# A change to a kernel

A Trainium2 kernel in raw Bass. Each change is traced through the code before it is run; then its result is given, and at the end why.

## The inputs

From the reference program:

~~~python
kernel_name = 'mk_conv_preact_d1_conv_nchw128_r2_c775bd'
_drawn_inputs = setup_inputs
def setup_inputs(seed: int=0):
    np.random.seed(seed)
    _w = jnp.asarray
    def _rec_inputs():
        import jax
        import jax.numpy as jnp
        _gk = jax.random.key(seed)
        x = -0.0002091 + 1 * jax.random.normal(jax.random.fold_in(_gk, 1), (32, 64, 56, 56), jnp.float32)
        return x
    x = _rec_inputs()
    def _L0_conv_setup():
        import jax, jax.numpy as jnp
        import numpy as np
        from jax import lax
        BN_EPS = 1e-05
        W_BITS = 8
        def quantize_weight(w, bits):
            qmax = 2.0 ** (bits - 1) - 1.0
            scale = jnp.max(jnp.abs(w)) / qmax
            wq = jnp.round(w / scale) * scale
            return w + lax.stop_gradient(wq - w)
        def conv3x3(x, w, b):
            y = lax.conv_general_dilated(x, w, window_strides=(1, 1), padding=((1, 1), (1, 1)), dimension_numbers=('NCHW', 'OIHW', 'NCHW'))
            return y + b[None, :, None, None]
        def batchnorm(x, gamma, beta):
            mu = jnp.mean(x, axis=(0, 2, 3), keepdims=True)
            var = jnp.var(x, axis=(0, 2, 3), keepdims=True)
            xhat = (x - mu) * lax.rsqrt(var + BN_EPS)
            return gamma[None, :, None, None] * xhat + beta[None, :, None, None]
        key = jax.random.key(seed)
        ks = jax.random.split(key, 5)
        N, C, H, W = (32, 64, 56, 56)
        x = jax.random.normal(ks[0], (N, C, H, W), dtype=jnp.float32)
        w1 = jax.random.normal(ks[1], (C, C, 3, 3), dtype=jnp.float32) * 0.05
        b1 = jax.random.normal(ks[2], (C,), dtype=jnp.float32) * 0.01
        w2 = jax.random.normal(ks[3], (C, C, 3, 3), dtype=jnp.float32) * 0.05
        b2 = jax.random.normal(ks[4], (C,), dtype=jnp.float32) * 0.01
        return {'x': x, 'w1': w1, 'b1': b1, 'gamma1': jnp.ones((C,), jnp.float32), 'beta1': jnp.zeros((C,), jnp.float32), 'w2': w2, 'b2': b2, 'gamma2': jnp.ones((C,), jnp.float32), 'beta2': jnp.zeros((C,), jnp.float32)}
    _L0_conv_all = _L0_conv_setup()
    _L0_conv_in = {k: v for k, v in _L0_conv_all.items() if k in ('w1', 'b1', 'gamma1', 'beta1', 'w2', 'b2', 'gamma2', 'beta2')}
    del _L0_conv_all
    return {'x': x, 'L0_conv_w1': _L0_conv_in['w1'], 'L0_conv_b1': _L0_conv_in['b1'], 'L0_conv_gamma1': _L0_conv_in['gamma1'], 'L0_conv_beta1': _L0_conv_in['beta1'], 'L0_conv_w2': _L0_conv_in['w2'], 'L0_conv_b2': _L0_conv_in['b2'], 'L0_conv_gamma2': _L0_conv_in['gamma2'], 'L0_conv_beta2': _L0_conv_in['beta2']}
def setup_inputs(seed=0):
    import zlib
    import numpy as np
    out = dict(_drawn_inputs(seed))
    spreads = {'L0_conv_gamma1': (1.0, 0.2),
     'L0_conv_beta1': (0.0, 0.1),
     'L0_conv_gamma2': (1.0, 0.2),
     'L0_conv_beta2': (0.0, 0.1)}
    factors = {}
    for name, (base, spread) in spreads.items():
        noise = np.random.default_rng([zlib.crc32(name.encode()), seed]).standard_normal(out[name].shape)
        drawn = base * np.exp(spread * noise) if base else spread * noise
        out[name] = jnp.asarray(drawn.astype(out[name].dtype))
    for name, factor in factors.items():
        out[name] = (out[name] * factor).astype(out[name].dtype)
    return out
~~~

## The kernel

This version passes the check below. Parts that the changes do not touch are left out, as marked.

~~~python
from contextlib import ExitStack
import concourse.bass as bass
from concourse import mybir
F32 = mybir.dt.float32
F16 = mybir.dt.float16
BF16 = mybir.dt.bfloat16
U32 = mybir.dt.uint32
ALU = mybir.AluOpType
ACT = mybir.ActivationFunctionType
AX = mybir.AxisListType
P = 128
GN_EPS = 1e-5
# ... lines 13 to 18 left out
def conv_block_kernel(nc, x, w1, b1, g1, be1, w2, b2, g2, be2, out):
    NIMG, C, H, W = x.shape
    assert C == 64 and H == 56 and W == 56 and NIMG == 32
    NP = NIMG // 2
    PIX = H * W
    J = H // 2
    KB = J + 1
    AREA = 2 * KB * W
    RB = 7
    CH = RB * W
    NQ = J // RB
    NT = C * 9
    RES = 13
# ... lines 32 to 38 stand in the diff
    PAIR2 = [*range(SPILL, NP), *range(SPILL)]
    SLOT2 = [t + SPILL if t < RES - SPILL else t - (RES - SPILL) for t in range(NP)]
    PAIR3 = [*PAIR2[SPILL:2 * SPILL], PAIR2[NP - 1], *PAIR2[2 * SPILL:NP - 1], *PAIR2[:SPILL]]
    SLOT3 = [*SLOT2[SPILL:2 * SPILL], None, *SLOT2[2 * SPILL:NP - 1], *SLOT2[SPILL:2 * SPILL]]
    FREE = SLOT2[NP - 1]
    IN_PSUM = SPILL
    CUTS = [[0, CH, 2 * CH, 4 * CH, 6 * CH, PIX], [0, 4 * CH, PIX]] + [[0, PIX]] * (NP - 2)
    PARTS = [NQ + 1 if u == IN_PSUM else len(CUTS[u]) - 1 for u in range(NP)]
# ... lines 47 to 61 stand in the diff
        def psum(name, shape, dt):
            return ctx.enter_context(nc.psum_tensor(name, shape, dt))
        def sem(name):
            return ctx.enter_context(nc.semaphore(name))
        y1_spill = nc.dram_tensor("y1_spill", [SPILL, P, AREA], F32, kind="Internal").ap()
        y2_spill = nc.dram_tensor("y2_spill", [SPILL, P, PIX], F32, kind="Internal").ap()
        slots = sb("slots", [P, RES, AREA], F32)
# ... lines 69 to 76 left out
        wraw = [part(NT)[0:C], part(NT)[0:C]]
        wq = [part(NT // 2).bitcast(BF16)[0:C].rearrange("o (t i) -> o t i", t=9) for _ in range(2)]
        identf = part(C)[0:C]
        identb = part(C // 2).bitcast(BF16)[0:C]
        wabsb = part(P)[0:C]
        par_rows = part(P)[0:32]
# ... lines 83 to 85 left out
        eye = part(32)
# ... lines 87 to 89 left out
        ytotal = part(2)
# ... lines 91 to 93 left out
        bn_avg = sb("bn_avg", [P, P], F32)
# ... lines 95 to 113 left out
        bn_mv = sb("bn_mv", [P, 2], F32)
        bn_acc = [sb(f"bn_acc{n}", [P, 2], F32) for n in (1, 2)]
# ... lines 116 to 119 left out
        stat_ps = psum("stat_ps", [P, 512], F32)
        wt_ps = psum("wt_ps", [P, 2 * 512], BF16)
        weights_loaded = [sem(f"weights_loaded{n}") for n in (1, 2)]
        params_loaded = sem("params_loaded")
# ... lines 124 to 128 left out
        params_spread = sem("params_spread")
        params_ready = sem("params_ready")
        absmax_ready = sem("absmax_ready")
        absmax_spread = sem("absmax_spread")
        qscale_ready = sem("qscale_ready")
        inverse_ready = sem("inverse_ready")
        rounded = sem("rounded")
        quantised = sem("quantised")
# ... lines 137 to 143 stand in the diff
        gn_swapped = sem("gn_swapped")
        gn_var_ready = sem("gn_var_ready")
        gn_sd_ready = sem("gn_sd_ready")
        gn_chain = sem("gn_chain")
        gn_pool = sem("gn_pool")
        gn_scale_ready = sem("gn_scale_ready")
        gn_coef_ready = sem("gn_coef_ready")
        act_ready = sem("act_ready")
        direct_act = [sem(f"direct_act{n}") for n in (1, 2)]
        hi_ready = [sem(f"hi_ready{n}") for n in (1, 2)]
        lo_ready = [sem(f"lo_ready{n}") for n in (1, 2)]
        round_done = [sem(f"round_done{n}") for n in (1, 2)]
        evacuated = [sem(f"evacuated{n}") for n in (1, 2)]
        bn_seen = [sem(f"bn_seen{n}") for n in (1, 2)]
# ... lines 158 to 161 left out
        bn_sums = [sem(f"bn_sums{n}") for n in (1, 2)]
        bn_combined = [sem(f"bn_combined{n}") for n in (1, 2)]
# ... lines 164 to 168 left out
        y1_spilled = [sem(f"y1_spilled{n}") for n in range(SPILL)]
        y1_loaded = [sem(f"y1_loaded{n}") for n in range(SPILL)]
        y2_spilled = [sem(f"y2_spilled{n}") for n in range(SPILL)]
        y2_loaded = [sem(f"y2_loaded{n}") for n in range(SPILL)]
# ... lines 173 to 178 left out
        first_stored = [sem(f"first_stored{n}") for n in range(SPILL + 1)]
        out_stored = sem("out_stored")
        A1, B1, A2 = bn_w[:, 0, 8:9], bn_w[:, 0, 9:10], bn_w[:, 1, 8:9]
        def pair_view(t, i):
            return t[2 * i:2 * i + 2].rearrange("n c h w -> (n c) (h w)")
        def piece(ap, ph, j):
            flat = lambda a: a.rearrange("p s r w -> p s (r w)")
            if ph == 0:
                v = ap[:, 0:2 * (J - 1) * W].rearrange("p (s r w) -> p s r w", s=2, w=W)
# ... lines 188 to 194 stand in the diff
        def slot_of(ph, t):
            return slots[:, (t % RES) if ph == 0 else SLOT2[t]]
        def hi_of(t):
            return split[:, t % 2, 0]
        def lo_of(t):
            return split[:, t % 2, 1]
        def round_rows(slot, ph, q):
            if ph == 0:
                v = slot.rearrange("p (s m) -> p s m", s=2)[:, :, W:]
            else:
                v = slot[:, 0:PIX].rearrange("p (s m) -> p s m", s=2)
            return v[:, :, q * CH:(q + 1) * CH]
        x3_buffers = [slots[:, FREE, 0:PIX], *(
            split[:, k].rearrange("p h a -> p (h a)").bitcast(F32)[:, 0:PIX] for k in range(2)), xa[:, 0:PIX]]
        spread_ps = stat_ps[:, 0:C]
        params_ps = stat_ps[:, C:C + 6]
        combined_ps = stat_ps[:, CH + 8:CH + 10]
# ... lines 212 to 215 left out
        def part_of(ap, u, k):
# ... lines 217 to 219 left out
            if k < NQ - 1:
                return halves[:, :, k * CH:(k + 1) * CH]
            return halves[:, k - (NQ - 1), (NQ - 1) * CH:NQ * CH]
        def sums_of(u, k):
            if u != IN_PSUM:
                return part_of(slots[:, SLOT3[u], 0:PIX], u, k)
            if k < NQ - 1:
                return conv_ps[:, BUF[k], :, 0:CH]
            return bank_of(1, NP - 1, NQ - 1, k - (NQ - 1))[:, 0:CH]
# ... lines 229 to 242 stand in the diff
                sp.wait_ge(evacuated[0], NQ * (t + 1))
                if t >= 1:
# ... lines 245 to 250 stand in the diff
                    sp.dma_start(y1_spill[n], slots[:, n]).then_inc(y1_spilled[n], 16)
                if t - 1 in SPILL_AT:
                    n = SPILL_AT.index(t - 1)
                    sp.wait_ge(y1_spilled[n], 16)
                    sp.dma_start(slots[:, n, 0:PIX], pair_view(x, RES + n)).then_inc(x_loaded[RES + n], 16)
            for t in range(SPILL):
                sp.wait_ge(evacuated[1], NQ * (t + 1))
                sp.dma_start(y2_spill[t], slots[:, SLOT2[t], 0:PIX]).then_inc(y2_spilled[t], 16)
            for t in range(SPILL):
                sp.wait_ge(evacuated[1], NQ * (t + SPILL + 1))
                sp.wait_ge(bn_seen[1], NQ * (t + 1))
                sp.wait_ge(y2_spilled[t], 16)
                sp.dma_start(slots[:, SLOT2[NP - SPILL + t]], y1_spill[t]).then_inc(y1_loaded[t], 16)
            sp.wait_ge(evacuated[1], NQ * (2 * SPILL + 1))
            sp.wait_ge(lo_ready[1], NQ)
            sp.dma_start(x3_buffers[3], pair_view(x, PAIR3[3])).then_inc(x3_loaded[3], 16)
            sp.wait_ge(lo_ready[1], NQ * NP)
            sp.dma_start(x3_buffers[0], pair_view(x, PAIR3[0])).then_inc(x3_loaded[0], 16)
            sp.wait_ge(round_done[1], NQ * (NP - 1))
            sp.dma_start(x3_buffers[1], pair_view(x, PAIR3[1])).then_inc(x3_loaded[1], 16)
            sp.wait_ge(round_done[1], NQ * NP)
            sp.dma_start(x3_buffers[2], pair_view(x, PAIR3[2])).then_inc(x3_loaded[2], 16)
            for u in range(NP):
                dst = pair_view(out, PAIR3[u])
                src = x3_buffers[3] if u == IN_PSUM else slots[:, SLOT3[u], 0:PIX]
                for k in range(PARTS[u]):
                    sp.wait_ge(out_ready, FIRST[u] + k + 1)
# ... lines 278 to 285 stand in the diff
        @block.gpsimd
        def _(pool):
            def evacuation_scale(n):
                pool.wait_ge(qscale_ready, n + 1)
                nc.gpsimd.tensor_scalar(evac_scale[:, n:n + 1], qscale[:, n:n + 1],
                                        1.0 / (GN_SCALE, BN_SCALE)[n], None, ALU.mult).then_inc(evac_scale_ready, 1)
                pool.wait_ge(evac_scale_ready, n + 1)
            nc.gpsimd.memset(identf, 0.0).then_inc(consts_set, 1)
# ... lines 294 to 297 left out
            nc.gpsimd.memset(bn_avg[:, :], 0.0).then_inc(consts_set, 1)
            nc.gpsimd.memset(neg_round, -ROUND).then_inc(consts_set, 1)
            nc.gpsimd.memset(pos_round, ROUND).then_inc(consts_set, 1)
            pool.wait_ge(consts_set, 7)
            evacuation_scale(0)
            pool.wait_ge(eye_made, 1)
            for a in range(4):
# ... lines 305 to 311 stand in the diff
            for t in range(NJ, NP):
                m = t % 2
                base = STEPS * (t - NJ)
                tmp = lambda c: gn_tmp[:, m, c:c + 1]
                pool.wait_ge(gn_swapped, t + 1)
                nc.gpsimd.tensor_tensor(tmp(0), gn_mv[:, m, 0:1], gn_swap[:, m, 0:1], ALU.subtract).then_inc(gn_pool, 1)
                nc.gpsimd.tensor_tensor(gn_sum[:, m, :], gn_mv[:, m, :], gn_swap[:, m, :], ALU.add).then_inc(gn_pool, 1)
                pool.wait_ge(gn_pool, base + 1)
                nc.gpsimd.tensor_scalar(tmp(1), tmp(0), tmp(0), 0.5, ALU.mult, ALU.mult).then_inc(gn_pool, 1)
                pool.wait_ge(gn_pool, base + 3)
                nc.gpsimd.tensor_scalar(tmp(2), gn_sum[:, m, 1:2], tmp(1), 2 * GN_EPS, ALU.add, ALU.add).then_inc(gn_pool, 1)
# ... lines 323 to 325 left out
                nc.gpsimd.tensor_scalar(tmp(4), tmp(3), tmp(3), tmp(2), ALU.mult, ALU.mult).then_inc(gn_pool, 1)
                pool.wait_ge(gn_pool, base + 6)
                nc.gpsimd.tensor_scalar(tmp(5), tmp(4), -0.5 * GN_GAIN, 1.5 * GN_GAIN, ALU.mult, ALU.add).then_inc(gn_pool, 1)
                pool.wait_ge(gn_pool, base + 7)
                nc.gpsimd.tensor_tensor(gn_s_all[:, t:t + 1], tmp(5), tmp(3), ALU.mult).then_inc(gn_scale_ready, 1)
                pool.wait_ge(gn_scale_ready, t - NJ + 1)
                nc.gpsimd.tensor_scalar(gn_b_all[:, t:t + 1], gn_s_all[:, t:t + 1], gn_sum[:, m, 0:1], -0.5, ALU.mult,
                                        ALU.mult).then_inc(gn_coef_ready, 1)
            evacuation_scale(1)
        @block.scalar
        def _(sc):
            sc.dma_start(wraw[0], w1.rearrange("o i a b -> o (i a b)")).then_inc(weights_loaded[0], 16)
            for r, v in enumerate((b1, g1, be1, b2, g2, be2)):
                sc.dma_start(par_rows[r:r + 1].rearrange("r (h c) -> r h c", h=2),
                             v.rearrange("(r c) -> r c", r=1).unsqueeze(1).to_broadcast([1, 2, C])).then_inc(params_loaded, 16)
            sc.dma_start(wraw[1], w2.rearrange("o i a b -> o (i a b)")).then_inc(weights_loaded[1], 16)
            def affine(ph, t):
                if ph == 0:
                    return ACT.Identity, gn_b_all[:, t:t + 1], gn_s_all[:, t:t + 1]
                return ACT.Relu, B1, A1
            def wait_source(ph, t):
                if ph == 0:
                    sc.wait_ge(gn_coef_ready, t + 1)
                elif t >= NP - SPILL:
                    sc.wait_ge(y1_loaded[t - (NP - SPILL)], 16)
                else:
                    sc.wait_ge(halo_done, 32 * (PAIR2[t] + 1))
            def hi_whole(ph, t):
                func, bias, scale = affine(ph, t)
                wait_source(ph, t)
                nc.scalar.activation(whole(hi_of(t), ph), whole(slot_of(ph, t), ph), func, bias=bias,
                                     scale=scale).then_inc(hi_ready[ph], NQ)
            def hi_piece(ph, t, j):
                func, bias, scale = affine(ph, t)
                if j == 0:
                    wait_source(ph, t)
                for h, a in zip(piece(hi_of(t), ph, j), piece(slot_of(ph, t), ph, j)):
                    ins = nc.scalar.activation(h, a, func, bias=bias, scale=scale)
                ins.then_inc(hi_ready[ph], 1)
            def hi_and_act(t, j):
                hi_piece(0, t, j)
                func, bias, scale = affine(0, t)
# ... lines 368 to 373 stand in the diff
                    if t == 0:
                        sc.wait_ge(hi_ready[1], NQ)
                        sc.wait_ge(direct_act[1], NQ)
                    else:
                        sc.wait_ge(lo_ready[1], 2 * NQ)
                dst = round_rows(slot_of(ph, t), ph, q)
                src, bias, scale = conv_ps[:, BUF[q], :, 0:CH], par[:, 3 * ph:3 * ph + 1], evac_scale[:, ph:ph + 1]
                total = None
                if ph == 0 and (t, q) in SUMMED:
                    n = SUMMED.index((t, q))
                    total = ysums[:, 0, n:n + 1]
                if (ph, t, q) == (0, NP - 1, NQ - 1):
                    nc.scalar.activation(dst[:, 1], src[:, 1], ACT.Identity, bias=bias, scale=scale).then_inc(half_taken, 1)
                    sc.wait_ge(half_seen, 1)
                    dst, src = dst[:, 0], src[:, 0]
                nc.scalar.activation(dst, src, ACT.Identity, bias=bias, scale=scale, accum_out=total).then_inc(evacuated[ph], 1)
            def sum_squares(t, q):
                if (t, q) in SUMMED:
                    n = SUMMED.index((t, q))
                    if n >= 2:
                        sc.wait_ge(squared, n - 1)
                    nc.scalar.activation(squares[n % 2], conv_ps[:, BUF[q], :, 0:CH], ACT.Square, bias=par[:, 0:1],
                                         scale=evac_scale[:, 0:1], accum_out=ysums[:, 1, n:n + 1]).then_inc(squared, 1)
            def weight_round(n):
# ... lines 398 to 406 stand in the diff
                nc.scalar.activation(gn_sd[:, :], gn_tmp[:, t % 2, 2:3], ACT.Sqrt).then_inc(gn_sd_ready, 1)
# ... lines 408 to 415 stand in the diff
            hi_and_act(0, 1)
            hi_and_act(0, 2)
            sc.wait_ge(params_ready, 1)
            sc.wait_ge(evac_scale_ready, 1)
            evacuate(0, 0, 0)
            hi_and_act(0, 3)
            evacuate(0, 0, 1)
            gn_sqrt(1)
            evacuate(0, 0, 2)
            hi_piece(0, 1, 0)
            evacuate(0, 0, 3)
            hi_and_act(1, 1)
            evacuate(0, 1, 0)
# ... lines 429 to 464 stand in the diff
            def bn_sqrt(ph):
                sc.wait_ge(bn_var_ready[ph], 1)
                nc.scalar.activation(bn_sd[:, ph:ph + 1], bn_w[:, ph, 3:4], ACT.Sqrt, scale=-1.0).then_inc(bn_sd_ready[ph], 1)
            bn_sqrt(0)
            sc.wait_ge(bn_coef_ready[0], 1)
            sc.wait_ge(evac_scale_ready, 2)
            for j in range(4):
                hi_piece(1, 0, j)
            evacuate(1, 0, 0)
            hi_piece(1, 1, 0)
            evacuate(1, 0, 1)
            hi_piece(1, 1, 1)
            hi_piece(1, 1, 2)
            evacuate(1, 0, 2)
# ... lines 479 to 486 left out
            sc.wait_ge(skip_coef, 3)
            for u in range(NP):
                if u >= 6:
                    if u - 4 == IN_PSUM:
                        sc.wait_ge(first_stored[IN_PSUM], 16 * PARTS[IN_PSUM])
                    else:
                        sc.wait_ge(out_ready, FIRST[u - 3])
                    sc.dma_start(x3_buffers[u % 4], pair_view(x, PAIR3[u])).then_inc(x3_loaded[u % 4], 16)
                if u >= NP - SPILL:
                    sc.wait_ge(y2_loaded[u - (NP - SPILL)], 16)
                bias, scale = skip_b[:, PAIR3[u]:PAIR3[u] + 1], A2
                if u == IN_PSUM:
                    sc.wait_ge(last_affine, 1)
                    bias, scale = bn_w[:, 1, 11:12], bn_w[:, 1, 10:11]
                for k in range(PARTS[u]):
                    y = sums_of(u, k)
                    nc.scalar.activation(y, y, ACT.Identity, bias=bias, scale=scale).then_inc(u_ready, 1)
        @block.vector
        def _(dve):
            def chain(semaphore):
                n = 0
                def step(ins):
                    nonlocal n
                    n += 1
                    ins.then_inc(semaphore, 1)
                    dve.wait_ge(semaphore, n)
# ... lines 513 to 515 left out
            def make_identities():
# ... lines 517 to 520 left out
                nc.vector.tensor_tensor(eye, idxt, idx, ALU.is_equal).then_inc(eye_made, 1)
# ... lines 522 to 525 left out
                nc.vector.tensor_copy(identb, identf).then_inc(ident_made, 1)
            def weight_absmax(n):
# ... lines 528 to 530 left out
                nc.vector.tensor_scalar(wabsb, ones[0:C, :], wabs[0:C, n:n + 1], None, ALU.mult).then_inc(absmax_ready, 1)
            def weight_scale(n):
                dve.wait_ge(absmax_spread, n + 1)
                setup_step(nc.vector.tensor_reduce(wstat[:, n:n + 1], spread_ps, AX.X, ALU.max))
                nc.vector.tensor_scalar(qscale[:, n:n + 1], wstat[:, n:n + 1], 1.0 / QMAX, None, ALU.mult).then_inc(qscale_ready, 1)
                dve.wait_ge(qscale_ready, n + 1)
                nc.vector.reciprocal(wstat[:, n + 2:n + 3], qscale[:, n:n + 1]).then_inc(inverse_ready, 1)
            def power_of_two():
# ... lines 539 to 544 left out
                setup_step(nc.vector.tensor_scalar(pow2[:, 1:2], pabs[:, 0:1], BN_SCALE, None, ALU.mult))
                setup_step(nc.vector.tensor_scalar(bn_affine[:, 0, 0:1], par[:, 1:2], 0.5, pow2[:, 1:2], ALU.mult, ALU.mult))
                setup_step(nc.vector.tensor_scalar(bn_affine[:, 0, 1:2], par[:, 2:3], pow2[:, 1:2], None, ALU.mult))
                setup_step(nc.vector.tensor_scalar(bn_affine[:, 1, 0:1], par[:, 4:5], 0.5, None, ALU.mult))
# ... lines 549 to 552 left out
            def conv2_matrix():
                dve.wait_ge(transposed, 2)
                nc.vector.tensor_scalar(wmat[1][:, :, :].rearrange("p t o -> p (t o)"), wt_ps[:, 0:NT], pow2[:, 0:1], None,
                                        ALU.mult).then_inc(wmat_ready, 1)
            def gn_stats(t, first=0, stop=NGN):
# ... lines 558 to 569 stand in the diff
            def gn_aggregate(t):
                m = t % 2
                dve.wait_ge(gn_tuples, t + 1)
                if t >= 2:
                    dve.wait_ge(gn_coef_ready, t - 1)
                nc.vector.bn_aggr(gn_mv[:, m, :], gn_tup[:, m].rearrange("p a b -> p (a b)")).then_inc(gn_aggregated, 1)
                dve.wait_ge(gn_aggregated, t + 1)
                nc.vector.stream_shuffle(gn_swap[:, m, :], gn_mv[:, m, :], [n ^ 1 for n in range(32)]).then_inc(gn_swapped, 1)
            def gn_variance(t):
# ... lines 579 to 581 left out
                nc.vector.tensor_tensor(gn_sum[:, m, :], gn_mv[:, m, :], gn_swap[:, m, :], ALU.add)
                gn_step(nc.vector.tensor_tensor(tmp(0), gn_mv[:, m, 0:1], gn_swap[:, m, 0:1], ALU.subtract))
                gn_step(nc.vector.tensor_scalar(tmp(1), tmp(0), tmp(0), 0.5, ALU.mult, ALU.mult))
                nc.vector.tensor_scalar(tmp(2), gn_sum[:, m, 1:2], tmp(1), 2 * GN_EPS, ALU.add, ALU.add).then_inc(gn_var_ready, 1)
            def gn_coefficients(t):
# ... lines 587 to 593 left out
                nc.vector.tensor_scalar(gn_b_all[:, t:t + 1], gn_s_all[:, t:t + 1], gn_sum[:, m, 0:1], -0.5, ALU.mult,
                                        ALU.mult).then_inc(gn_coef_ready, 1)
# ... lines 596 to 598 left out
            def area_of(ph, t, j):
                if apart(ph, t, j):
                    return slots[:, RES - 1] if ph == 0 else xa
                return slot_of(ph, t)
            def act(ph, t, j=None):
                scale, bias = (gn_s_all[:, t:t + 1], gn_b_all[:, t:t + 1]) if ph == 0 else (A1, B1)
                views = lambda ap: [whole(ap, ph)] if j is None else piece(ap, ph, j)
# ... lines 606 to 608 left out
                    dve.wait_ge(gn_coef_ready, t + 1)
                for a, s in zip(views(area_of(ph, t, j)), views(slot_of(ph, t))):
                    ins = nc.vector.tensor_scalar(a, s, scale, bias, ALU.mult, ALU.add)
                ins.then_inc(direct_act[ph], 1)
                acted[ph] += 1
# ... lines 614 to 621 stand in the diff
                    if ph == 0:
                        ins = nc.vector.tensor_tensor(l, a, h, ALU.subtract)
                    else:
                        ins = nc.vector.scalar_tensor_tensor(out=l, in0=a, scalar=0.0, in1=h, op0=ALU.max, op1=ALU.subtract)
                ins.then_inc(lo_ready[ph], NQ if j is None else 1)
            def act_and_lo(ph, t, j=None):
                act(ph, t, j)
                lo(ph, t, j)
            bn_steps = [chain(s) for s in bn_step]
            taken = [0, 0]
            def bn_stats(ph, *rounds):
                for t, q in rounds:
# ... lines 634 to 636 left out
                    first = BN_GROUPS[ph][g - 1] if g else 0
                    if n == first and g:
                        dve.wait_ge(bn_sums[ph], g)
                    last = (ph, t, q) == (0, NP - 1, NQ - 1)
                    raw = last or (ph, t) == (1, NP - 1)
                    if raw:
                        dve.wait_ge(round_done[ph], NQ * t + q + 1)
                        dve.wait_ge(evac_scale_ready, ph + 1)
                        rows = [bank_of(ph, t, q, s)[:, 0:CH] for s in range(2)]
                    else:
                        dve.wait_ge(evacuated[ph], NQ * t + q + 1)
                        rows = [round_rows(slot_of(ph, t), ph, q)[:, s] for s in range(2)]
                    for s in range(2):
                        if last and s == 1:
                            ins.then_inc(half_seen, 1)
                            dve.wait_ge(half_taken, 1)
                        ins = nc.vector.bn_stats(bn_tup[:, 2 * (n - first) + s, :], rows[s])
                    ins.then_inc(bn_seen[ph], 1)
                    taken[ph] += 1
                    if n + 1 == BN_GROUPS[ph][g]:
                        bn_accumulate(ph, first, n + 1, raw)
            def bn_accumulate(ph, first, stop, raw):
                step = bn_steps[ph]
                mean, second = bn_mv[:, 0:1], bn_mv[:, 1:2]
                dve.wait_ge(bn_seen[ph], stop)
                step(nc.vector.bn_aggr(bn_mv[:, :], bn_tup[:, 0:2 * (stop - first), :].rearrange("p a b -> p (a b)")))
                if raw:
# ... lines 664 to 671 stand in the diff
                step = bn_steps[0]
# ... lines 673 to 679 stand in the diff
                v = lambda c: bn_w[:, ph, c:c + 1]
                mean, neg_mean, neg_var, root = v(0), v(4), v(3), v(5)
                half_gamma, beta = bn_affine[:, ph, 0:1], bn_affine[:, ph, 1:2]
                dve.wait_ge(bn_combined[ph], 1)
                step(nc.vector.tensor_copy(bn_w[:, ph, 0:2], combined_ps))
                step(nc.vector.scalar_tensor_tensor(out=v(2), in0=mean, scalar=mean, in1=v(1), op0=ALU.mult, op1=ALU.subtract))
                nc.vector.tensor_scalar(neg_var, v(2), 0.0, BN_EPS, ALU.min, ALU.subtract).then_inc(bn_var_ready[ph], 1)
                step(nc.vector.tensor_scalar(neg_mean, mean, -1.0, None, ALU.mult))
                dve.wait_ge(bn_sd_ready[ph], 1)
                step(nc.vector.reciprocal(root, bn_sd[:, ph:ph + 1]))
                nc.vector.tensor_tensor(v(7), root, half_gamma, ALU.mult)
                step(nc.vector.scalar_tensor_tensor(out=v(6), in0=root, scalar=root, in1=neg_var, op0=ALU.mult, op1=ALU.mult))
                step(nc.vector.scalar_tensor_tensor(out=v(8), in0=v(6), scalar=3.0, in1=v(7), op0=ALU.add, op1=ALU.mult))
                shift = nc.vector.scalar_tensor_tensor(out=v(9), in0=v(8), scalar=neg_mean, in1=beta, op0=ALU.mult, op1=ALU.add)
                if ph == 0:
                    shift.then_inc(bn_coef_ready[0], 1)
                else:
                    nc.vector.tensor_scalar(v(10), v(8), evac_scale[:, 1:2], None, ALU.mult)
                    step(shift)
                    nc.vector.tensor_scalar(skip_b[:, :], gn_b_all[:, :], v(9), None, ALU.add).then_inc(skip_coef, 1)
                    dve.wait_ge(skip_coef, 3)
                    i = PAIR3[IN_PSUM]
                    nc.vector.tensor_scalar(v(11), v(8), par[:, 3:4], skip_b[:, i:i + 1], ALU.mult, ALU.add).then_inc(last_affine, 1)
            def skip_coefficients():
                nc.vector.tensor_scalar(skip_s[:, :], gn_s_all[:, :], 1.0 / GN_SCALE, None, ALU.mult).then_inc(skip_coef, 1)
                nc.vector.tensor_scalar(gn_b_all[:, :], gn_b_all[:, :], 1.0 / GN_SCALE, None, ALU.mult).then_inc(skip_coef, 1)
# ... lines 706 to 714 left out
            gn_aggregate(0)
# ... lines 716 to 719 left out
            lo(0, 0, 0)
            gn_stats(1, 0, 3)
            lo(0, 0, 1)
            gn_stats(1, 3, 5)
            lo(0, 0, 2)
            gn_stats(1, 5, NGN)
            gn_aggregate(1)
            gn_variance(1)
# ... lines 728 to 762 stand in the diff
                    weight_absmax(1)
                if t == NP - 3:
                    weight_scale(1)
                    power_of_two()
                if t == NP - 1:
# ... lines 768 to 771 left out
                else:
                    bn_stats(0, *BN_PLAN.get(t, ()))
                if t + 1 < NP:
                    act_and_lo(0, t + 1)
# ... lines 776 to 801 left out
            for u in range(NP):
                i = PAIR3[u]
                dve.wait_ge(x3_loaded[u % 4], XCOUNT[u])
                for k in range(PARTS[u]):
# ... lines 806 to 808 left out
                    nc.vector.scalar_tensor_tensor(out=y, in0=xs, scalar=skip_s[:, i:i + 1], in1=y, op0=ALU.mult,
                                                   op1=ALU.add).then_inc(sum_ready, 1)
                    dve.wait_ge(sum_ready, FIRST[u] + k + 1)
                    nc.vector.scalar_tensor_tensor(out=dst, in0=y, scalar=0.0, in1=xs, op0=ALU.max, op1=ALU.add).then_inc(out_ready, 1)
        @block.tensor
        def _(pe):
            def keep_warm(n, count):
                for _ in range(count):
                    nc.tensor.matmul(conv_ps[:, 0, 0, 0:CH], wmat[n][:, 0:2, :].rearrange("p t o -> p (t o)"),
                                     wmat[n][:, :, :].rearrange("p t o -> p (t o)")[:, 0:CH], start=True, stop=True)
            def spread_absmax(n):
# ... lines 820 to 827 stand in the diff
            TAPS = ((1, 1), (1, 0), (1, 2), (0, 1), (0, 0), (0, 2), (2, 1), (2, 0), (2, 2))
            def one_tile(ph, t, n, part, q, a, b, last):
                ky, kx = TAPS[n]
                src = part[C * a:C * a + C, t % 2]
                bank = bank_of(ph, t, q, a)[C * b:C * b + C, 0:CH].rearrange("p (r w) -> p r w", w=W)
                w0, w1 = max(0, 1 - kx), min(W, W + 1 - kx)
# ... lines 834 to 837 left out
                if ph == 0:
                    rows = src[:, 0:PIX].rearrange("p (r w) -> p r w", w=W)
                    top = J * b + RB * q + ky - 1
                else:
                    rows = src.rearrange("p (s r w) -> p s r w", s=2, w=W)[:, b]
# ... lines 843 to 849 left out
            def conv(ph, t, pieced=False, after=None):
                for q in range(NQ):
                    if q == 3 and (ph, t) == (1, NP - 1):
                        pe.wait_ge(bn_combined[0], 1)
# ... lines 854 to 858 left out
                    if ph == 0 and earlier in SUMMED:
                        pe.wait_ge(squared, SUMMED.index(earlier) + 1)
                    for part, ready in ((hi_all, hi_ready), (lo_all, lo_ready)):
# ... lines 862 to 868 left out
                                    mm = one_tile(ph, t, n, part, q, a, b, n == 8 and part is lo_all)
                    mm.then_inc(round_done[ph], 1)
                    if after and q in after:
                        after[q]()
            pe.wait_ge(ident_made, 1)
# ... lines 874 to 883 stand in the diff
            for t in range(NPC, NP - 4):
                conv(0, t)
            conv(0, NP - 4, False, {2: lambda: spread_absmax(1)})
            conv(0, NP - 3)
            conv(0, NP - 2, False, {2: lambda: weight_transposes(1)})
# ... lines 889 to 896 stand in the diff
            keep_warm(1, 16)
            bn_combine(0)
            keep_warm(1, 18)
            pe.wait_ge(evacuated[0], NQ * NP)
# ... lines 901 to 923 left out
~~~

## The check

Each version is built for the chip and then run in the instruction-level simulator with its race detector on. The run must end, and the outputs must be finite and agree with the reference within bounds. A version can fail by a data race, a semaphore race, a deadlock, NaN or inf, wrong values, a read of memory that it has not written, or a refusal by the build. The simulator fills memory that was never written with NaN and refuses most reads of bytes that still belong to an earlier tile.

## Change 1, to the kernel above

~~~diff
--- before.py
+++ after.py
@@ -32,7 +32,7 @@
     SPILL = NP - RES
     LEAD = 2
     NJ = 2
-    NPC = 4
+    NPC = 5
     BUF = (0, 1, 2, 1)
     GN_CHUNK = 8 * W
     NGN = PIX // GN_CHUNK
@@ -47,15 +47,16 @@
     FIRST = [sum(PARTS[:u]) for u in range(NP + 1)]
     XPARTS = [PARTS[u - 4] if 4 <= u < 6 else 1 for u in range(NP)]
     XCOUNT = [16 * sum(XPARTS[u % 4:u + 1:4]) for u in range(NP)]
-    ACT_MADE = [(t, j) for t in range(3) for j in range(1, 4)]
-    SUMMED = [(t, q) for t in range(4, 13) for q in (1, 0, 2, 3)] + [(13, 0), (13, 2), (14, 0), (14, 2), (15, 0)]
+    ACT_MADE = [*((t, j) for t in range(3) for j in range(1, 4)), (4, None)]
+    SUMMED = [(4, 0), (4, 2), (4, 3)] + [(t, q) for t in range(5, 13) for q in (1, 0, 2, 3)] + [(13, 0), (13, 2), (14, 0), (14, 2), (15, 0)]
     BN_PLAN = {4: [(0, 0)], 5: [(0, 1), (0, 2)], 6: [(0, 3), (1, 0)], 7: [(1, 1), (1, 2)], 8: [(1, 3), (2, 0)],
                9: [(2, 1), (2, 2)], 10: [(2, 3), (3, 0)], 11: [(3, 1), (3, 2)], 12: [(3, 3)],
-               14: [(13, 1), (13, 3), (14, 1)], 15: [(14, 3), (15, 1), (15, 2), (15, 3)]}
+               14: [(4, 1), (13, 1), (13, 3), (14, 1)], 15: [(14, 3), (15, 1), (15, 2), (15, 3)]}
     BN_ORDER = [[r for t in sorted(BN_PLAN) for r in BN_PLAN[t]], [(t, q) for t in range(NP) for q in range(NQ)]]
-    BN_GROUPS = ((16, 22, 23), (16, 32, 48, 60, 63, 64))
+    BN_GROUPS = ((16, 23, 24), (16, 32, 48, 60, 63, 64))
     assert sorted([*SUMMED, *BN_ORDER[0]]) == BN_ORDER[1]
     SPILL_AT = (6, 8, 10)
+    LOAD_BEHIND = {0: (5,), 1: (6,), 2: (7, 8), 3: (9, 10), 4: (11,), 5: (12,)}
     with ExitStack() as ctx:
         def sb(name, shape, dt):
             return ctx.enter_context(nc.sbuf_tensor(name, shape, dt))
@@ -137,7 +138,7 @@
         transposed = sem("transposed")
         wmat_ready = sem("wmat_ready")
         evac_scale_ready = sem("evac_scale_ready")
-        x0_loaded = [sem(f"x0_loaded{n}") for n in range(4)]
+        x0_loaded = [sem(f"x0_loaded{n}") for n in range(NGN)]
         x_loaded = [None, *[sem(f"x_loaded{t}") for t in range(1, NP)]]
         gn_tuples = sem("gn_tuples")
         gn_aggregated = sem("gn_aggregated")
@@ -188,7 +189,7 @@
                 first, stop = ((0, 10), (10, 17), (17, 24), (24, J - 1))[j]
                 return [flat(v[:, :, first:stop])] + ([ap[:, 2 * (J - 1) * W:PIX]] if j == 3 else [])
             v = ap.rearrange("p (s r w) -> p s r w", s=2, w=W)
-            first, stop = ((0, 10), (10, 17), (17, 24), (24, KB))[j]
+            first, stop = ((0, 9), (9, 16), (16, 23), (23, KB))[j]
             return [flat(v[:, :, first:stop])]
         def whole(ap, ph):
             return ap[:, 0:PIX] if ph == 0 else ap
@@ -229,14 +230,17 @@
         block = ctx.enter_context(nc.Block())
         @block.sync
         def _(sp):
-            rows = 16 * W
-            for n in range(4):
-                stop = min(PIX, (n + 1) * rows)
-                sp.dma_start(slots[:, 0, n * rows:stop], pair_view(x, 0)[:, n * rows:stop]).then_inc(x0_loaded[n], 16)
-            for t in range(1, RES - 1):
-                sp.dma_start(slots[:, t, 0:PIX], pair_view(x, t)).then_inc(x_loaded[t], 16)
-            sp.wait_ge(lo_ready[0], NQ + 1)
-            sp.dma_start(slots[:, RES - 1, 0:PIX], pair_view(x, RES - 1)).then_inc(x_loaded[RES - 1], 16)
+            for n in range(NGN):
+                cols = slice(n * GN_CHUNK, (n + 1) * GN_CHUNK)
+                sp.dma_start(slots[:, 0, cols], pair_view(x, 0)[:, cols]).then_inc(x0_loaded[n], 16)
+            def load_in_quarters(t):
+                n = PIX // 4
+                for k in range(4):
+                    sp.dma_start(slots[:, t, k * n:(k + 1) * n], pair_view(x, t)[:, k * n:(k + 1) * n]).then_inc(x_loaded[t], 16)
+            for t in range(1, 4):
+                load_in_quarters(t)
+            sp.wait_ge(round_done[0], 1)
+            load_in_quarters(4)
             for t in range(NP):
                 s = t % RES
                 v = slots[:, s].rearrange("p (s r w) -> p s r w", s=2, w=W)
@@ -245,6 +249,10 @@
                     sp.wait_ge(halo_done, 32 * t)
                 sp.dma_start(v[C:P, :, 0, :], v[0:C, :, J, :]).then_inc(halo_done, 16)
                 sp.dma_start(v[0:C, :, 0, :], v[C:P, :, 1, :]).then_inc(halo_done, 16)
+                for later in LOAD_BEHIND.get(t, ()):
+                    if later == RES - 1:
+                        sp.wait_ge(lo_ready[0], NQ + 1)
+                    load_in_quarters(later)
                 if t in SPILL_AT:
                     n = SPILL_AT.index(t)
                     sp.wait_ge(bn_seen[0], BN_ORDER[0].index((n, NQ - 1)) + 1)
@@ -278,8 +286,8 @@
                     sp.dma_start(part_of(dst, u, k), part_of(src, u, k)).then_inc(first_stored[u] if u <= SPILL else out_stored, 16)
                     if u < 2:
                         sp.dma_start(part_of(x3_buffers[u], u, k), part_of(pair_view(x, PAIR3[u + 4]), u, k)).then_inc(x3_loaded[u], 16)
-                if SPILL < u <= 2 * SPILL:
-                    n = u - SPILL - 1
+                if 1 <= u <= SPILL:
+                    n = u - 1
                     sp.wait_ge(first_stored[n], 16 * PARTS[n])
                     sp.dma_start(slots[:, SLOT3[n], 0:PIX], y2_spill[n]).then_inc(y2_loaded[n], 16)
             sp.wait_ge(out_stored, 16 * (NP - 1 - SPILL))
@@ -305,7 +313,7 @@
                 rows = slice(32 * a, 32 * a + 32)
                 for h in range(2):
                     cols = slice(C * h + 32 * (a % 2), C * h + 32 * (a % 2) + 32)
-                    nc.gpsimd.tensor_scalar(bn_avg[rows, cols], eye[rows, :], 0.5 / NP, None,
+                    nc.gpsimd.tensor_scalar(bn_avg[rows, cols], eye[rows, :], 0.5 / (NP * NQ), None,
                                             ALU.mult).then_inc(averages_made, 1)
                     pool.wait_ge(averages_made, 2 * a + h + 1)
             STEPS = 7
@@ -368,6 +376,10 @@
                 for a in piece(slot_of(0, t), 0, j):
                     ins = nc.scalar.activation(a, a, func, bias=bias, scale=scale)
                 ins.then_inc(act_ready, 1)
+            def act_whole(t):
+                func, bias, scale = affine(0, t)
+                a = whole(slot_of(0, t), 0)
+                nc.scalar.activation(a, a, func, bias=bias, scale=scale).then_inc(act_ready, 1)
             def evacuate(ph, t, q):
                 sc.wait_ge(round_done[ph], NQ * t + q + 1)
                 if ph == 1 and q == 0 and t < 2:
@@ -398,9 +410,10 @@
                 sc.wait_ge(inverse_ready, n + 1)
                 nc.scalar.activation(wraw[n], wraw[n], ACT.Identity, bias=pos_round,
                                      scale=wstat[0:C, n + 2:n + 3]).then_inc(rounded, 1)
-            def weight_quantise(n):
-                sc.wait_ge(rounded, n + 1)
-                nc.scalar.activation(wq[n], wraw[n].rearrange("o (i t) -> o t i", t=9), ACT.Identity,
+            def weight_quantise(n, first, stop):
+                if first == 0:
+                    sc.wait_ge(rounded, n + 1)
+                nc.scalar.activation(wq[n][:, first:stop], wraw[n].rearrange("o (i t) -> o t i", t=9)[:, first:stop], ACT.Identity,
                                      bias=neg_round).then_inc(quantised, 1)
             def gn_sqrt(t):
                 sc.wait_ge(gn_var_ready, t + 1)
@@ -408,8 +421,9 @@
             sc.wait_ge(consts_set, 7)
             nc.scalar.activation(warm[:, :], ones[:, 0:1], ACT.Sqrt)
             weight_round(0)
+            weight_quantise(0, 0, 5)
             gn_sqrt(0)
-            weight_quantise(0)
+            weight_quantise(0, 5, 9)
             hi_piece(0, 0, 0)
             sc.wait_ge(params_spread, 1)
             nc.scalar.copy(par[:, :], params_ps).then_inc(params_ready, 1)
@@ -429,36 +443,41 @@
             hi_and_act(1, 2)
             evacuate(0, 1, 1)
             hi_and_act(1, 3)
+            hi_piece(0, 2, 0)
             evacuate(0, 1, 2)
-            hi_piece(0, 2, 0)
+            hi_and_act(2, 1)
             evacuate(0, 1, 3)
-            hi_and_act(2, 1)
             hi_and_act(2, 2)
             evacuate(0, 2, 0)
+            hi_and_act(2, 3)
             evacuate(0, 2, 1)
-            hi_and_act(2, 3)
             hi_piece(0, 3, 0)
             evacuate(0, 2, 2)
             hi_piece(0, 3, 1)
+            hi_piece(0, 3, 2)
             evacuate(0, 2, 3)
-            hi_piece(0, 3, 2)
             hi_piece(0, 3, 3)
             evacuate(0, 3, 0)
             hi_whole(0, 4)
             evacuate(0, 3, 1)
+            act_whole(4)
             evacuate(0, 3, 2)
             for t in range(4, NP):
                 evacuate(0, t - 1, 3)
                 sum_squares(t - 1, 3)
+                if t == 4:
+                    evacuate(0, t, 0)
                 if t + 1 < NP:
                     hi_whole(0, t + 1)
-                evacuate(0, t, 0)
+                if t > 4:
+                    evacuate(0, t, 0)
                 evacuate(0, t, 1)
                 sum_squares(t, 1)
                 sum_squares(t, 0)
                 if t == NP - 3:
                     weight_round(1)
-                    weight_quantise(1)
+                    weight_quantise(1, 0, 5)
+                    weight_quantise(1, 5, 9)
                 evacuate(0, t, 2)
                 sum_squares(t, 2)
             evacuate(0, NP - 1, 3)
@@ -558,12 +577,12 @@
                 m = t % 2
                 if first == 0:
                     if t >= 1:
-                        dve.wait_ge(x_loaded[t], 16)
+                        dve.wait_ge(x_loaded[t], 64 if t < RES else 16)
                     if t >= 2:
                         dve.wait_ge(gn_aggregated, t - 1)
                 for n in range(first, stop):
-                    if t == 0 and n % 2 == 0:
-                        dve.wait_ge(x0_loaded[n // 2], 16)
+                    if t == 0:
+                        dve.wait_ge(x0_loaded[n], 16)
                     ins = nc.vector.bn_stats(gn_tup[:, m, n, :], slots[:, t % RES, n * GN_CHUNK:(n + 1) * GN_CHUNK])
                 if stop == NGN:
                     ins.then_inc(gn_tuples, 1)
@@ -614,8 +633,9 @@
             def lo(ph, t, j=None):
                 views = lambda ap: [whole(ap, ph)] if j is None else piece(ap, ph, j)
                 dve.wait_ge(hi_ready[ph], NQ * t + (NQ if j is None else j + 1))
-                if ph == 0 and (t, j) in ACT_MADE:
-                    dve.wait_ge(act_ready, ACT_MADE.index((t, j)) + 1)
+                made = (t, j) if (t, j) in ACT_MADE else (t, None)
+                if ph == 0 and made in ACT_MADE:
+                    dve.wait_ge(act_ready, ACT_MADE.index(made) + 1)
                 else:
                     dve.wait_ge(direct_act[ph], acted[ph])
                 for a, h, l in zip(views(area_of(ph, t, j)), views(hi_of(t)), views(lo_of(t))):
@@ -664,8 +684,12 @@
                     scale = evac_scale[:, ph:ph + 1]
                     nc.vector.tensor_scalar(mean, mean, scale, par[:, 3 * ph:3 * ph + 1], ALU.mult, ALU.add)
                     step(nc.vector.tensor_scalar(second, second, scale, scale, ALU.mult, ALU.mult))
-                step(nc.vector.scalar_tensor_tensor(out=second, in0=mean, scalar=mean, in1=second, op0=ALU.mult, op1=ALU.add))
-                nc.vector.scalar_tensor_tensor(out=bn_acc[ph][:, :], in0=bn_mv[:, :], scalar=float(stop - first) / NQ,
+                ins = nc.vector.scalar_tensor_tensor(out=second, in0=mean, scalar=mean, in1=second, op0=ALU.mult, op1=ALU.add)
+                if stop == BN_GROUPS[ph][-1]:
+                    ins.then_inc(bn_sums[ph], 1)
+                    return
+                step(ins)
+                nc.vector.scalar_tensor_tensor(out=bn_acc[ph][:, :], in0=bn_mv[:, :], scalar=float(stop - first),
                                                in1=bn_acc[ph][:, :], op0=ALU.mult, op1=ALU.add).then_inc(bn_sums[ph], 1)
                 dve.wait_ge(bn_sums[ph], BN_GROUPS[ph].index(stop) + 1)
             def bn_add_summed():
@@ -673,7 +697,7 @@
                 dve.wait_ge(evacuated[0], NQ * (NP - 1) + 1)
                 dve.wait_ge(squared, len(SUMMED))
                 step(nc.vector.tensor_reduce(ytotal, ysums, AX.X, ALU.add))
-                step(nc.vector.scalar_tensor_tensor(out=bn_acc[0][:, :], in0=ytotal, scalar=1.0 / PIX, in1=bn_acc[0][:, :],
+                step(nc.vector.scalar_tensor_tensor(out=bn_acc[0][:, :], in0=ytotal, scalar=0.5 / CH, in1=bn_acc[0][:, :],
                                                     op0=ALU.mult, op1=ALU.add))
             def bn_coefficients(ph):
                 step = chain(bn_chain[ph])
@@ -728,35 +752,40 @@
             lo(0, 0, 3)
             gn_coefficients(1)
             act(0, 1, 0)
-            gn_stats(2, 0, 2)
+            gn_stats(2, 0, 3)
             lo(0, 1, 0)
-            gn_stats(2, 2, 4)
+            gn_stats(2, 3, 6)
             lo(0, 1, 1)
-            gn_stats(2, 4, NGN)
+            gn_stats(2, 6, NGN)
             gn_aggregate(2)
+            gn_stats(3, 0, 2)
             lo(0, 1, 2)
-            gn_stats(3, 0, 3)
+            gn_stats(3, 2, 5)
             lo(0, 1, 3)
-            gn_stats(3, 3, NGN)
+            gn_stats(3, 5, 6)
+            act_and_lo(0, 2, 0)
+            gn_stats(3, 6, NGN)
             gn_aggregate(3)
-            act_and_lo(0, 2, 0)
             lo(0, 2, 1)
             gn_stats(4, 0, 3)
             lo(0, 2, 2)
             gn_stats(4, 3, NGN)
             gn_aggregate(4)
             lo(0, 2, 3)
+            gn_stats(5, 0, 2)
             act_and_lo(0, 3, 0)
-            gn_stats(5, 0, 2)
             act_and_lo(0, 3, 1)
+            gn_stats(5, 2, NGN)
+            gn_aggregate(5)
             act_and_lo(0, 3, 2)
-            gn_stats(5, 2, 5)
             act_and_lo(0, 3, 3)
-            gn_stats(5, 5, NGN)
-            gn_aggregate(5)
-            act_and_lo(0, 4)
+            gn_stats(6, 0, 4)
+            for j in range(4):
+                lo(0, 4, j)
+            gn_stats(6, 4, NGN)
+            gn_aggregate(6)
             for t in range(4, NP):
-                if t + LEAD < NP:
+                if 4 < t < NP - LEAD:
                     gn_stats(t + LEAD)
                     gn_aggregate(t + LEAD)
                 if t == NP - 4:
@@ -820,8 +849,9 @@
                 pe.wait_ge(absmax_ready, n + 1)
                 nc.tensor.transpose(spread_ps, wabsb, identf).then_inc(absmax_spread, 1)
             def weight_transposes(n):
-                pe.wait_ge(quantised, n + 1)
                 for tap in range(9):
+                    if tap in (0, 5):
+                        pe.wait_ge(quantised, 2 * n + (1 if tap == 0 else 2))
                     for h in range(2):
                         mm = nc.tensor.transpose(wt_ps[C * h:C * h + C, tap * C:tap * C + C], wq[n][:, tap, :], identb)
                 mm.then_inc(transposed, 1)
@@ -874,10 +904,11 @@
             pe.wait_ge(consts_set, 7)
             spread_absmax(0)
             keep_warm(1, 10)
+            pe.wait_ge(qscale_ready, 1)
+            pe.wait_ge(params_loaded, 6 * 16)
+            nc.tensor.transpose(params_ps, par_rows[0:6], identf[0:6, 0:6]).then_inc(params_spread, 1)
             weight_transposes(0)
             keep_warm(1, 2)
-            pe.wait_ge(params_loaded, 6 * 16)
-            nc.tensor.transpose(params_ps, par_rows[0:6], identf[0:6, 0:6]).then_inc(params_spread, 1)
             pe.wait_ge(wmat_ready, 1)
             for t in range(NPC):
                 conv(0, t, True)
@@ -889,8 +920,12 @@
             conv(0, NP - 1)
             def bn_combine(ph):
                 pe.wait_ge(averages_made, 8)
+                pe.wait_ge(bn_sums[ph], len(BN_GROUPS[ph]) - 1)
+                if ph == 1:
+                    pe.wait_ge(bn_seen[1], NQ * NP)
+                nc.tensor.matmul(combined_ps, bn_avg[:, :], bn_acc[ph][:, :], start=True, stop=False)
                 pe.wait_ge(bn_sums[ph], len(BN_GROUPS[ph]))
-                nc.tensor.matmul(combined_ps, bn_avg[:, :], bn_acc[ph][:, :], start=True, stop=True).then_inc(bn_combined[ph], 1)
+                nc.tensor.matmul(combined_ps, bn_avg[:, :], bn_mv[:, :], start=False, stop=True).then_inc(bn_combined[ph], 1)
             pe.wait_ge(evacuated[0], NQ * NP - 3)
             pe.wait_ge(squared, len(SUMMED))
             pe.wait_ge(wmat_ready, 2)
~~~

### Trace

1. Hunks in order.
- Constants: `NPC` becomes 5, `ACT_MADE` gains `(4, None)`, `SUMMED` loses (4,1), `BN_PLAN[14]` gains it, `BN_GROUPS[0]` is (16, 23, 24), `LOAD_BEHIND` is new.
- `x0_loaded` has NGN semaphores. Phase-1 `piece` cuts are 9, 16, 23.
- SP loads tiles 1 to 12 in quarters, the later ones behind halo DMAs.
- `y2_spill` reloads move to u = 1..3.
- `bn_avg` becomes 0.5/(NP·NQ). Scalar gains `act_whole`, a split `weight_quantise` and a new order.
- DVE: `gn_stats` waits, the `lo` wait, an early return in `bn_accumulate`, the `0.5 / CH` factor, a new order.
- PE: two `quantised` waits, the parameter transpose moved earlier, a two-matmul `bn_combine`.

2. Round partition. `BN_PLAN` holds 1+2·7+1 = 16 rounds for t = 4..12, then 4 and 4, which makes 24. `SUMMED` holds 3+32+5 = 40. The total is 64, so the assert holds. Groups are [0,16), [16,23), [23,24), and the last is (15,3) alone, the only raw one. `sum_squares` meets (4,0), (4,2), (4,3), (5,1), matching indices 0..3, so `squared` counts stay in order. Round (4,1) is read from slot 4 at t=14. Tiles 13 to 15 reuse only slots 0 to 2, so slot 4 still holds it.

3. Batchnorm weights. Is the mean still right? `bn_acc` now counts rounds: 16 + 7 from groups, and `ytotal` times 0.5/392 = 1/784, one round's elements per partition. The last group has size 1 in both phases (23→24, 63→64), so `bn_mv` with weight 1 is right. The matrix 0.5/64 averages two partition halves over 64 rounds. The early return comes after `second` gets `mean*mean`, so `bn_mv` holds the mean and second moment. Values agree.

4. Two-matmul ordering. The first matmul waits `bn_sums` ≥ len−1 and reads `bn_acc`; the second waits len and reads `bn_mv`. In phase 1, `bn_sums` 5 is the last `bn_acc` write. In phase 0, `bn_add_summed` also writes `bn_acc`, incrementing only its step semaphore. If it runs after group 2, `bn_sums` ≥ 2 alone would not cover it. PE also waits `wmat_ready` 2, which covers it if `conv2_matrix` follows the addition on DVE. The call order at `t == NP - 1` is left out. What shows is that `bn_add_summed` waits only for `evacuated` 61 and `squared`, both reachable before (15,2) is evacuated, the last round of group 2; placed there, `bn_sums` 2 covers it. This stays open, with no printed line showing a fault.

5. PSUM for that pair. `combined_ps` is `stat_ps` columns 400 and 401. The Trainium skill (PSUM) says a start clears bits, not data, over the bank, and that two engines in one bank and quadrant collide. In phase 1 columns 0 to 391 may hold conv results; `pe.wait_ge(bn_seen[1], NQ * NP)` finishes DVE's raw reads before the first matmul. The remaining `bn_accumulate` work reads only SBUF. No PE instruction stands between the two matmuls, so the second adds. `bn_mv` is next overwritten by phase-1 groups, after DVE has waited `bn_combined[0]`.

6. Tile 4 by pieces. `act_whole(4)` is the tenth `act_ready` increment (nine from `hi_and_act`). `lo(0,4,j)` maps to `(4, None)`, index 9, and waits 10. `hi_whole` adds 4, giving `hi_ready` 20, and `lo` adds one per piece. With `NPC` 5 conv(0,4) can start on piece 0. Can `evacuate(0,4,0)` then overwrite what `lo(0,4,1)` still reads? It writes flat rows 1..7 and 30..36. Piece 0 spans 0..9 and 27..36; piece 1 starts at 10 and 37. For q=1, rows 8..14 and 37..43 lie within pieces 0 and 1 (0..16, 27..43). For q=2, rows 15..21 and 44..50 lie within 0..23 and 27..50. The writes stay within consumed rows. The in-place act and the evacuations are both on Scalar, with `round_done` between.

7. Phase-1 cuts. Round q reads stored rows up to 7q+8: 8, 15, 22 against cuts 9, 16, 23. The bottom halo of the lower partitions is stored in row 0, piece 0, since `v[0:C, :, 0, :]` receives `v[C:P, :, 1, :]`; round 3 needs nothing past row 28. In-place evacuation for t<2 waits all of `hi_ready`, `direct_act` or `lo_ready`, so it does not rely on the cuts.

8. Loads. Seven chunks of 448 make 3136, and `gn_stats(0)` waits each `x0_loaded[n]`. A tile's four quarters add 64 and the wait is for 64, so no partial completion passes; tiles 13 to 15 still use one DMA and 16. `LOAD_BEHIND` covers 5..12 once each. Could a load wait on its own consumer? Tile 4 needs `round_done` 1, before any `gn_stats(4)`. Tile 5 needs `evacuated` 4, tile 6 needs 8, tiles 7 and 8 need 12. DVE meets `gn_stats(5)` after `lo(0,2,3)`, `gn_stats(6)` after tile 3's `lo`, `gn_stats(7)` at loop t=5. Tile 12 needs `evacuated` 24 and is read at t=10. No cycle appears.

9. DVE and Scalar order. `act_and_lo(0,2,0)` needs `hi_piece(0,2,0)`, which follows `evacuate(0,1,1)`; `lo(0,1,1)` precedes it on DVE. `act_and_lo(0,3,0)` needs `evacuate(0,2,1)`; `lo(0,2,1)` is earlier. `lo(0,4,0)` needs `evacuate(0,3,1)`; `lo(0,3,1)` is earlier. `act_and_lo(0,5)` needs `hi_whole(0,5)` after `evacuate(0,4,0)`, which needs `lo(0,4,0)`, also earlier. `gn_aggregate(6)` waits `gn_coef_ready` 5, from pool for tile 4, aggregated before. Loop stats cover 7..15 (t = 5..13). Split buffers: `hi_piece(0,2,0)` follows `evacuate(0,0,3)`, and `hi_whole(0,4)` follows `evacuate(0,2,3)`, so neither overwrites operands that conv still reads.

10. Weights and parameters. `quantised` reaches 1, 2, 3, 4; taps 0..4 wait 2n+1, taps 5..8 wait 2n+2, matching slices 0:5 and 5:9. `gn_sqrt(0)` already preceded the quantisation, so no new cycle forms. The early `params_ps` write shares a bank with `spread_ps`; `pe.wait_ge(qscale_ready, 1)` comes after DVE's reduction has read it, and `params_loaded` 96 covers the rows.

11. `y2` reload: u=1 waits `first_stored[0]`, whose stores were issued at u=0; u=2 and 3 likewise. `SLOT3[0..2]` equals `SLOT3[13..15]`, and Scalar waits `y2_loaded` at u ≥ 13. `y2_spilled` was waited on earlier by the same queue. The reload hits no live data.

12. Weighing. No printed line yields a fault. The riskiest new access is the early read of `bn_acc[0]` by the first combining matmul; `bn_sums` ≥ 2 together with `wmat_ready` 2 closes it for the likely placements, though the deciding call order is hidden. The piecewise overwrite of slot 4 is closed by the row cuts in `piece`. The forecast is a pass, with a data race on `bn_acc` as the main residual risk.

Verdict before the run: it passes the check (chance of passing: 78 in 100).

### Result

The version passed the check. It also gave the right result on a Trainium2 chip.

## Why change 1 passed

A near version failed with a data race:

~~~text
PsumBankConflict: PSUM bank conflict (core 0): DVE READ(stat_ps) and the earlier PE WRITE(stat_ps) both use PSUM bank 6, partitions 0-31, and nothing orders them: the earlier instruction is PE instruction #9496 and engine DVE is only synchronized with PE instructions through #9495.
Prior Instruction I-11928 :  PE Matmult wait:S[bn_sums2]>=5 out=[dt.float32@stat_ps_set+400:[[512, 128], [1, 2]]] in=[dt.float32@bn_acc2_set:[[2, 128], [1, 2]], dt.float32@bn_avg_set:[[128, 128], [1, 128]]] start_tensor_calc=True stop_tensor_calc=False tile_size=(128, 128) tile_position=(0, 0) 
[cut]
~~~

From that version to this one:

~~~diff
--- before.py
+++ after.py
@@ -922,4 +922,6 @@
                 pe.wait_ge(averages_made, 8)
                 pe.wait_ge(bn_sums[ph], len(BN_GROUPS[ph]) - 1)
+                if ph == 1:
+                    pe.wait_ge(bn_seen[1], NQ * NP)
                 nc.tensor.matmul(combined_ps, bn_avg[:, :], bn_acc[ph][:, :], start=True, stop=False)
                 pe.wait_ge(bn_sums[ph], len(BN_GROUPS[ph]))
~~~

The riskiest spot is the first matmul of `bn_combine(1)`. It now starts one group early, after `pe.wait_ge(bn_sums[ph], len(BN_GROUPS[ph]) - 1)`, which is `bn_sums` 5 of 6 in phase 1. That value is reached after round 63 of `(16, 32, 48, 60, 63, 64)`, while DVE still has to read the last round, (15,3), raw from PSUM in `bn_stats`.

`combined_ps` lies in `stat_ps` at columns 400 and 401. The near version lacks `pe.wait_ge(bn_seen[1], NQ * NP)`. Its message shows a PE matmul waiting `bn_sums2 >= 5` and writing `stat_ps` at offset 400, bank 6, unordered with a DVE read of `stat_ps`. The DVE instruction is not printed; it is likely the `bn_stats` of (15,3), since DVE was synchronised only through the PE instruction just before that matmul.

With the line, PE waits for `bn_seen` 64, one increment per round, so the raw read has ended. The later `bn_accumulate` steps touch only SBUF. The rule that two engines may not be in one PSUM bank and quadrant together comes from the message and the Trainium skill's PSUM page; disjoint columns do not help. Before the change the matmul waited for all six `bn_sums`, which protected the same read.

The trace in hindsight. The forecast was right. Step 5 decided it: "finishes DVE's raw reads before the first matmul" names the line that the near version lacks.

Step 12, however, ranks "the early read of `bn_acc[0]`" as the riskiest access, while the near version broke at the `stat_ps` bank of step 5.

Steps 4 and 12 rest partly on the left-out calls around `bn_add_summed` and `conv2_matrix`; "for the likely placements" is a guess. Step 5 also relies on left-out calls for `bn_mv`, and on `bank_of` for "may hold conv results"; the message shows DVE does read `stat_ps`. The clean run settles the `bn_acc` doubt for the simulator's race detector, without showing which line closes it.

To carry over. When a PSUM matmul is split so that its first half starts on a lower semaphore count, check which reads of that bank by other engines the old, higher count ended, even at other columns, and that a new wait covers them.
